# A change to a kernel

A Trainium2 kernel in raw Bass. Each change is traced through the code before it is run; then its result is given, and at the end why.

## The inputs

From the reference program:

~~~python
kernel_name = 'mk_xattn_ffn_d2_seqx_r8_52f7ee'
~~~

The reference program's inputs, by name, type and shape:

~~~text
x: float32 [8, 256, 128]
ctx_1024: float32 [8, 256, 128]
mask_Bx1xSxS2_ik1: int32 [8, 1, 256, 256]
L0_xattn_Wq: float32 [128, 128]
L0_xattn_bq: float32 [128]
L0_xattn_Wk: float32 [128, 128]
L0_xattn_bk: float32 [128]
L0_xattn_Wv: float32 [128, 128]
L0_xattn_bv: float32 [128]
L0_xattn_Wo: float32 [128, 128]
L0_xattn_bo: float32 [128]
L0_ffn_w1: float32 [512, 128]
L0_ffn_conv_w: float32 [512, 1, 3]
L0_ffn_conv_b: float32 [512]
L0_ffn_w2: float32 [128, 512]
L1_xattn_Wq: float32 [128, 128]
L1_xattn_bq: float32 [128]
L1_xattn_Wk: float32 [128, 128]
L1_xattn_bk: float32 [128]
L1_xattn_Wv: float32 [128, 128]
L1_xattn_bv: float32 [128]
L1_xattn_Wo: float32 [128, 128]
L1_xattn_bo: float32 [128]
L1_ffn_router_w: float32 [8, 128]
L1_ffn_fc1_w: float32 [8, 512, 128]
L1_ffn_fc2_w: float32 [8, 128, 512]
~~~

## The kernel

This version passes the check below. Parts that the changes do not touch are left out, as marked.

~~~python
import numpy as np
import concourse.bass as bass
from concourse import mybir
from contextlib import ExitStack
F32 = mybir.dt.float32
F32R = mybir.dt.float32r
BF16 = mybir.dt.bfloat16
I32 = mybir.dt.int32
U32 = mybir.dt.uint32
ALU = mybir.AluOpType
ACT = mybir.ActivationFunctionType
AX = mybir.AxisListType
P = 128
DMA = 16
# ... lines 15 to 50 left out
def build(nc, inp, out):
    NB, S, D = inp["x"].shape
    NT = S // P
    H = 16
    DH = D // H
    SETS, HPS = 4, 4
    HR = P // HPS
    FF = inp["L0_ffn_w1"].shape[0]
    FC = FF // P
    E, EH, _ = inp["L1_ffn_fc1_w"].shape
    EC = EH // P
    GT = 4
    NTT = NB * NT
    NG = NTT // GT
    NTOK = NTT * P
    EARLY_B = NB - 3
    PACK, PACKS = 4, 4
    RING = PACK * PACKS
    EARLY = (EARLY_B * S * 2 // P - (E - 1)) // PACK * PACK
    TILES = NTOK * 2 // P + E - 1
    LATE = TILES - EARLY
    ROW = D + 2
    WR = 3
    SLOTS = ((E - 1) * NTT + TILES + RING - 1) // RING * RING * P
    QSCALE = float(1.0 / np.sqrt(np.float32(DH)))
    assert D == P and DH * H == D and SETS * HPS == H
    with ExitStack() as ctx:
        def sb(name, shape, dt=F32):
            return ctx.enter_context(nc.sbuf_tensor(name, shape, dt))
        def sem(name):
            return ctx.enter_context(nc.semaphore(name))
        ps = ctx.enter_context(nc.psum_tensor("ps", [P, 8, 512], F32))
        BANKS_S = (0, 1)
        BANKS_T = (2, 3, 4)
        BANK_O = (5, 6)
        BANK_M = 7
        BANK_W = (0, 1)
        BANK_X = (2, 3, 4)
# ... lines 89 to 96 left out
        ident = sb("ident", [P, P])
# ... lines 98 to 127 left out
        DA = DH + 1
# ... lines 129 to 149 left out
        r_x = sb("r_x", [P, S])
        bv_wide = r_x[:, :].rearrange("p (l m) -> p l m", l=2)
        rows = sb("rows", [P, 2, 2, NT, ROW])
# ... lines 153 to 156 left out
        r_log = [sb(f"r_log{r}", [P, NT, E]) for r in range(2)]
        r_top = sb("r_top", [P, NT, 8])
        r_idx = sb("r_idx", [P, NT, 8], U32)
        r_gap = sb("r_gap", [P, NT])
        r_pick = sb("r_pick", [P, 2, NT, E])
        r_member = [sb(f"r_member{r}", [P, NT, E], BF16) for r in range(2)]
        r_before = [sb(f"r_before{r}", [P, NT + 1, E], BF16) for r in range(2)]
# ... lines 164 to 170 stand in the diff
        t_limit = sb("t_limit", [1, 2, NTT])
        t_upto = sb("t_upto", [1, E, E])
        t_cmp = sb("t_cmp", [1, E, NTT])
        t_sums = sb("t_sums", [1, E, E])
        t_count = sb("t_count", [1, 2, E])
        t_end = sb("t_end", [1, 2, E])
        t_done = sb("t_done", [1, 3, E])
# ... lines 178 to 180 left out
        t_first = sb("t_first", [1, LATE])
        t_past = sb("t_past", [1, LATE, E - 1])
        t_prod = sb("t_prod", [1, LATE, E - 1])
        t_red = sb("t_red", [1, 2, LATE])
        t_tab = [sb(f"t_tab{w}", [1, 2, LATE], I32) for w in range(2)]
# ... lines 186 to 202 left out
        slots_dram = nc.dram_tensor("slots_dram", (SLOTS, ROW), F32).ap()
# ... lines 204 to 232 left out
        class Att:
            def __init__(self, n):
# ... lines 235 to 240 left out
                self.s_ps, self.s_max = s("s_ps"), s("s_max")
# ... lines 242 to 251 left out
                    return
                self.k_in, self.k_q = s("mask_in"), s("mask_q")
                self.kT_ps, self.kT_sb = s("maskT_ps"), s("maskT_sb")
                self.r_x, self.r_ps, self.r_log = s("router_x"), s("router_ps"), s("router_logits")
                self.r_top = s("router_top")
                self.r_member = s("router_member")
                self.r_gap, self.r_half, self.r_w = s("router_gap"), s("router_tanh"), s("router_weight")
                self.rank_ps, self.rank_sb = s("rank_ps"), s("rank_sb")
                self.slot = s("slot")
                self.rows = s("rows")
                self.scattered = s("scattered")
        ln_pre, ln_a0, ln_f0, ln_a1 = Ln("pre"), Ln("a0"), Ln("f0"), Ln("a1")
        att = [Att("a0"), Att("a1")]
        fa_kept = sem("fa_kept")
        h_ps, h_act = sem("h_ps"), sem("h_act")
        g_ps, g_stat, g_round, g_int = sem("g_ps"), sem("g_stat"), sem("g_round"), sem("g_int")
        gi_ps, gi_sb, fy_ps, fx_new = sem("gi_ps"), sem("gi_sb"), sem("fy_ps"), sem("fx_new")
        t_op, t_ready = sem("t_op"), sem("t_ready")
        landed = [sem(f"landed{s}") for s in range(PACKS)]
        y_out = [sem(f"y_out{s}") for s in range(PACKS)]
        m_xT_ps, m_xT_sb = sem("m_xT_ps"), sem("m_xT_sb")
# ... lines 273 to 278 left out
        def after(b, k):
            return not isinstance(b, int) or b > k
        def bodies(eng, body, part, between={}):
            if part == "head":
                body(-2, 0)
                return
            if part == "tail":
                body(NB + 1, 1)
                return
            if part in ("main 1", "rest 1"):
                for b in range(-1 if part == "main 1" else 0, NB):
# ... lines 290 to 300 left out
        def misc_bank(l, b):
            if l == 1 and isinstance(b, int) and b < 0:
                return BANKS_HEAD[b + 2]
            return BANK_M
# ... lines 305 to 311 left out
        def one(t, b):
            return t[:, bass.ds(b, 1)].rearrange("p o f -> p (o f)")
        def x_tiles(b):
            return x_res[:, bass.ds(b * NT, NT), :]
        def x_tile(b, i):
            return x_res[:, bass.ds(b * NT + i, 1), :].rearrange("p o d -> p (o d)")
# ... lines 318 to 324 left out
        def ln_stats(eng, s, b, produced):
# ... lines 326 to 330 left out
            if s is ln_f0 and b > 0:
# ... lines 332 to 340 left out
        def ln_apply(eng, s, b, add_bias=None):
# ... lines 342 to 347 left out
            if add_bias is not None:
# ... lines 349 to 369 left out
        def xn_transposes(eng, s, b, bank, col, ready):
            eng.wait_ge(*ready)
            for i in range(NT):
                last = eng.transpose(ps[:, bank, col + i * P:col + (i + 1) * P], xn[:, i, :], ident[:, :])
# ... lines 374 to 382 left out
        def max_loads(eng, a, b, r, half):
            eng.wait_ge(a.mT_sb, b * 2 + half + 1)
            for part in range(2):
                eng.dma_start(q_stack[r][part:part + (HPS - 1) * HR + 1:HR, 2 * half:2 * half + 2, :].bitcast(F32),
                              maxT[part * HPS:(part + 1) * HPS, half, :, :]).then_inc(a.m_in[half], DMA)
        def context_load(eng, a, b):
            eng.dma_start(ctx_in[:, :, :], inp["ctx_1024"][bass.ds(b, 1)].rearrange("o (i p) d -> p (o i) d", p=P)
                          ).then_inc(a.ctx_in, DMA)
        def mask_load(eng, a, b):
            m_src = inp["mask_Bx1xSxS2_ik1"][bass.ds(b, 1)]
            eng.dma_start(mask_in[:, :, :], m_src.rearrange("o u (i p) k -> p (o u i) k", p=P)).then_inc(a.k_in, DMA)
        def expert_load(eng, e):
            eng.dma_start(fc_raw[e % 4][:, 0, :].rearrange("p (c d) -> p c d", c=EC),
                          inp["L1_ffn_fc1_w"][e].rearrange("(c p) d -> p c d", p=P)).then_inc(fc_loaded[e % 4], DMA)
            eng.dma_start(fc_raw[e % 4][:, 1, :], inp["L1_ffn_fc2_w"][e]).then_inc(fc_loaded[e % 4], DMA)
        def in_packs(s):
            return len([j for j in range(TILES) if j // PACK % PACKS == s])
# ... lines 400 to 410 stand in the diff
            a = att[l]
            def body(b, r):
                if l == 1 and b == -2:
                    eng.wait_ge(att[0].cT_ps, NB)
                    context_load(eng, a, 0)
                    mask_load(eng, a, 0)
# ... lines 417 to 420 left out
                elif exists(b + 2) and after(b, -1 if l == 1 else -2):
# ... lines 422 to 432 left out
                if exists(b + 2):
                    eng.wait_ge(a.qk_lo, b + 3)
                    if after(b, -1):
# ... lines 436 to 456 left out
            bodies(eng, body, part, between)
        @block.sync
        def _(eng):
# ... lines 460 to 486 left out
            eng.dma_start(slots_dram.rearrange("(p t r) w -> p t (r w)", p=P, r=RING),
# ... lines 488 to 494 left out
            attention_sync(eng, 1, "main 1")
            def rows_load(j, first):
                g = j // PACK
                if g >= PACKS and j % PACK == 0:
                    eng.wait_ge(y_out[g % PACKS], g // PACKS * PACK * DMA)
                eng.dma_start(x_ring[:, j % RING, :], slots_dram[bass.ds(first, P), :]).then_inc(landed[g % PACKS], DMA)
            a = att[1]
            eng.wait_ge(t_ready, 1)
            firsts = table_values(eng, 0, 1)
            eng.wait_ge(a.scattered, EARLY_B * 2 * NT * DMA)
# ... lines 505 to 514 stand in the diff
            for g in range(NG):
                eng.dma_start(y_back[:, g, :, :], y_src[:, :, g * GT * D:(g + 1) * GT * D]).then_inc(landed[g], DMA)
            dst = out.rearrange("b (i p) d -> p (b i) d", p=P)
            for g in range(NG):
                eng.wait_ge(y_added, 2 * g + 2)
                eng.dma_start(dst[:, g * GT:(g + 1) * GT, :], x_res[:, g * GT:(g + 1) * GT, :]).then_inc(out_stored, DMA)
            eng.wait_ge(out_stored, NG * DMA)
        def route_members(eng, t, r):
            a = att[1]
            eng.wait_ge(a.r_top, 3 * t + 3)
            eng.tensor_tensor(r_gap[:, :], r_top[:, :, 0], r_top[:, :, 1], ALU.subtract).then_inc(a.r_gap, 1)
            if after(t, 0):
                eng.wait_ge(a.rank_ps, t)
            eng.tensor_tensor(r_member[r][:, :, :], r_pick[:, 0, :, :], r_pick[:, 1, :, :], ALU.add).then_inc(a.r_member, 1)
            eng.tensor_copy(r_before[r][:, 0, :], r_before[1 - r][:, NT, :])
            eng.wait_ge(a.r_member, t * 3 + 1)
            eng.tensor_tensor(r_before[r][:, 1, :], r_before[1 - r][:, NT, :], r_member[r][:, 0, :], ALU.add
                              ).then_inc(a.r_member, 1)
            eng.wait_ge(a.r_member, t * 3 + 2)
            eng.tensor_tensor(r_before[r][:, 2, :], r_before[r][:, 1, :], r_member[r][:, 1, :], ALU.add
                              ).then_inc(a.r_member, 1)
        def row_copies(eng, t, r):
            a = att[1]
            if after(t, 1):
                eng.wait_ge(a.scattered, (t - 1) * 2 * NT * DMA)
            for k in range(2):
                eng.tensor_copy(rows[:, r, k, :, D].bitcast(I32), ids[:, k, bass.ds(t * NT, NT)])
            eng.wait_ge(ln_a1.xn, t + 1)
            eng.tensor_copy(rows[:, r, 1, :, 0:D], rows[:, r, 0, :, 0:D]).then_inc(a.rows, 1)
        def route_weights(eng, t, r):
            a = att[1]
            eng.wait_ge(a.r_half, t + 1)
            for k in range(2):
                last = eng.tensor_scalar(rows[:, r, k, :, D + 1], r_gap[:, :], (0.5, -0.5)[k], 0.5, ALU.mult, ALU.add)
            last.then_inc(a.r_w, 1)
        def route_slots(eng, t, r):
            a = att[1]
            eng.wait_ge(a.rank_sb, t + 1)
            eng.tensor_tensor(r_place[:, :, :], r_rank[:, 0:NT, :], e_base[:, None, :].to_broadcast([P, NT, E]), ALU.add
                              ).then_inc(a.slot, 1)
# ... lines 555 to 568 stand in the diff
                eng.wait_ge(zero_stored, 3 * DMA)
            eng.wait_ge(a.rows, t + 1)
            eng.wait_ge(a.r_w, t + 1)
            eng.wait_ge(a.slot, t * 7 + 7)
# ... lines 573 to 579 stand in the diff
            slot = j % RING
            eng.wait_ge(m_y_sb, j + 1)
            eng.indirect_dma_start(
                out=y_dram[:, :], out_offset=bass.IndirectOffsetOnAxis(ap=x_ring[:, slot, D:D + 1].bitcast(U32), axis=0),
                in_=x_ring[:, slot, 0:D], in_offset=None, bounds_check=2 * NTOK - 1, oob_is_err=False
            ).then_inc(y_out[j // PACK % PACKS], DMA)
        def moe_gpsimd(eng):
            route_members(eng, NB - 2, 0)
# ... lines 588 to 599 stand in the diff
        def attention_gpsimd(eng, l, part, between={}):
            a = att[l]
            s = (ln_a0, ln_a1)[l]
            def body(b, r):
                if l == 0 and exists(b - 2):
                    quantise_rows(eng, s, b - 2)
                if l == 1 and exists(b + 2):
                    hold(eng, a.k_in, (b + 3) * DMA)
                    if exists(b):
                        hold(eng, a.s_max, (b + 1) * 16)
# ... lines 610 to 614 left out
                if l == 1 and exists(b - 2):
                    route_members(eng, b - 2, r)
                if l == 1 and b == NB - 1:
                    route_weights(eng, b - 2, r)
                    route_slots(eng, b - 2, r)
                    ln_power(eng, s, b - 1)
                    rows_scatter(eng, b - 2, r, (0,))
                    row_copies(eng, b - 1, 1 - r)
                    rows_scatter(eng, b - 2, r, (1,))
# ... lines 624 to 626 left out
                if l == 1 and exists(b - 1):
                    row_copies(eng, b - 1, 1 - r)
                if exists(b + 1):
                    max_parts(b + 1, 1)
                if l == 1 and exists(b - 2):
                    route_weights(eng, b - 2, r)
                    route_slots(eng, b - 2, r)
                    rows_scatter(eng, b - 2, r)
            def max_parts(b, half):
                if after(b, 0):
                    eng.wait_ge(a.mT_ps, b * 2)
                hold(eng, a.s_max, b * 16 + half * 8 + 8)
                src = row_max[:, :, half * 8:half * 8 + 8].rearrange("p i (s j) -> p i s j", j=HPS)
                hi, lo = (max_split[:, :, half, :, part, :] for part in range(2))
# ... lines 641 to 643 left out
            bodies(eng, body, part, between)
        @block.gpsimd
        def _(eng):
            eng.memset(ident[:, :], 0.0).then_inc(const_ready, 1)
            eng.memset(zeros[:, :], 0.0).then_inc(const_ready, 1)
            eng.wait_ge(const_ready, 1)
            eng.affine_select(out=ident[:, :], in_=ident[:, :], compare_op=ALU.not_equal, fill=1.0, base=0,
# ... lines 651 to 704 left out
        def ffn_silu(eng, b, r):
            if after(b, 0):
# ... lines 707 to 711 left out
        def expert_copy(eng, u):
            eng.wait_ge(fc_ps, u + 1)
            eng.activation(experts[:, u * EC * P:(u + 1) * EC * P], ps[:, BANKS_E[u % 3], :], ACT.Copy).then_inc(fc_done, 1)
            if u % 2 == 1 and u // 2 + 4 < E:
                expert_load(eng, u // 2 + 4)
        def context_copy(eng, a, t, bank):
            eng.wait_ge(a.cT_ps, t + 1)
            eng.activation(ctxT[t % 2][:, :], ps[:, bank, 0:S], ACT.Copy).then_inc(a.cT_sb, 1)
        def high_parts(eng, l, bank):
            for w, bias in enumerate((bq[l], bk[l])):
                last = eng.activation(qk_parts[:, 4 * w:4 * w + 2, :],
                                      ps[:, bank, None, w * S:(w + 1) * S].to_broadcast([P, 2, S]),
                                      ACT.Identity, bias=bias[:, 0:1])
            last.then_inc(att[l].qk_hi, 1)
        def max_copy(eng, l, b, half):
            a = att[l]
            eng.wait_ge(a.mT_ps, b * 2 + half + 1)
            if after(b, 0):
# ... lines 730 to 732 left out
            bank = (BANK_M, BANK_O[0])[half]
            eng.activation(maxT[:, half, :, :].rearrange("p s q -> p (s q)"), ps[0:2 * HPS, bank, :],
                           ACT.Copy).then_inc(a.mT_sb, 1)
        def value_copy(eng, l, t):
# ... lines 737 to 742 left out
            eng.activation(v_heads[t % 2][:, :, :, 0:DH],
                           ps[:, BANK_M, 0:NT * D].rearrange("p (i h d) -> p i h d", i=NT, d=DH),
                           ACT.Copy).then_inc(a.v_sb, 1)
        def mask_copy(eng, t):
            a = att[1]
            eng.wait_ge(a.kT_ps, t + 1)
            eng.activation(mask_k[t % 2][:, :, :].rearrange("p k q -> p (k q)"), ps[:, BANK_M, :],
                           ACT.Copy, scale=-1.0 / MASK_A).then_inc(a.kT_sb, 1)
        def ffn_weight_copies(eng, k):
            eng.wait_ge(wT_ps, k + 2)
            bank = (BANK_X + BANK_O)[k]
# ... lines 754 to 757 left out
            eng.activation(dst, ps[:, bank, 0:dst.shape[-1]], ACT.Copy).then_inc(wT_sb, 1)
        def logits_copy(eng, t, r):
            a = att[1]
            eng.wait_ge(a.r_ps, t + 1)
            if after(t, 1):
                eng.wait_ge(a.r_top, 3 * (t - 1))
            eng.activation(r_log[r][:, :, :].rearrange("p i e -> p (i e)"), ps[:, BANK_M, 0:NT * E],
                           ACT.Copy).then_inc(a.r_log, 1)
        def gap_tanh(eng, t):
# ... lines 767 to 778 stand in the diff
            if after(t, 0):
                eng.wait_ge(a.slot, t * 7)
            if t == EARLY_B:
                eng.wait_ge(t_ready, 1)
            eng.activation(r_rank[:, :, :].rearrange("p n e -> p (n e)"), ps[:, BANK_M, S:S + (NT + 1) * E],
                           ACT.Copy).then_inc(a.rank_sb, 1)
        def attention_scalar(eng, l, part, between={}):
            a, at = att[l], AT[l]
            s = (ln_a0, ln_a1)[l]
            def body(b, r):
                for n in range(H):
                    if exists(b):
                        eng.wait_ge(a.t_ps, b * 16 + n + 1)
                        if n % HPS == 0 and (n >= 8 or after(b, 0)):
# ... lines 793 to 795 left out
                    if l == 0 and n == at["a_x"] and exists(b - 2):
                        eng.wait_ge(s.xT, b - 1)
                        eng.activation(one(xnT_all, b - 2), ps[:, BANK_M, 0:S], ACT.Copy).then_inc(s.xs, 1)
                    if l == 1 and n == at["a_log"] and exists(b - 2):
                        logits_copy(eng, b - 2, r)
                    if n == at["a_ctx"] and exists(b + 2):
                        eng.wait_ge(a.cT_ps, b + 3)
                        eng.activation(ctxT[r][:, :], ps[:, misc_bank(l, b), 0:S], ACT.Copy).then_inc(a.cT_sb, 1)
# ... lines 804 to 807 left out
                    if n == at["a_norm"] and exists(b - 1):
                        eng.wait_ge(a.nT_ps, b)
                        eng.activation(o_normT[:, :], ps[:, BANK_O[1], 0:S], ACT.Copy).then_inc(a.nT_sb, 1)
                    if n == at["a_v"] and exists(b + 1):
# ... lines 812 to 816 left out
                        eng.activation(v_heads[1 - r][:, :, :, 0:DH],
                                       ps[:, BANK_M, 0:NT * D].rearrange("p (i h d) -> p i h d", i=NT, d=DH),
                                       ACT.Copy).then_inc(a.v_sb, 1)
                    if n == at["a_qk"] and exists(b + 2):
                        eng.wait_ge(a.qk_ps, b + 3)
                        if after(b, -2):
# ... lines 823 to 834 left out
                        ffn_silu(eng, 0, 0)
                    if l == 1 and n == 12 and exists(b - 2):
                        gap_tanh(eng, b - 2)
                    if n == at["a_out0"] and exists(b):
                        out_copy(b, 0)
                    if n == at["a_max0"] and exists(b + 1):
                        max_copy(eng, l, b + 1, 0)
# ... lines 842 to 848 stand in the diff
                eng.wait_ge(a.pv, b * 4 + 2 * half + 2)
                if after(b, 0):
                    eng.wait_ge(a.oT_ps, b * 2)
                eng.activation(o_raw[:, half, :], ps[:, BANK_O[half], 0:S], ACT.Copy).then_inc(a.o_sb, 1)
            bodies(eng, body, part, between)
        def moe_scalar(eng):
            a = att[1]
            def token_copy(j):
# ... lines 857 to 859 left out
                eng.activation(m_xT[:, j % 2, :], ps[:, BANK_XT, 0:P], ACT.Copy).then_inc(m_xT_sb, 1)
            def silu(j):
# ... lines 862 to 864 left out
                eng.activation(m_h[:, j % 2, :, :].rearrange("p c t -> p (c t)"), ps[:, BANK_W[j % 2], :],
                               ACT.Silu).then_inc(m_act, 1)
            def y_copy(j):
                eng.wait_ge(m_y_ps, j + 1)
                eng.wait_ge(m_xT_ps, j + 1)
                eng.activation(x_ring[:, j % RING, 0:D], ps[:, BANK_Y[j % 2], 0:D], ACT.Copy,
                               scale=x_ring[:, j % RING, D + 1:D + 2]).then_inc(m_y_sb, 1)
            def step(j):
                if j + 2 < TILES:
                    token_copy(j + 2)
                if j + 1 < TILES:
# ... lines 876 to 881 left out
            eng.activation(o_raw[:, 1, :], ps[:, BANK_O[1], 0:S], ACT.Copy).then_inc(a.o_sb, 1)
# ... lines 883 to 886 left out
            eng.activation(o_normT[:, :], ps[:, BANK_O[1], 0:S], ACT.Copy).then_inc(a.nT_sb, 1)
            token_copy(2)
            silu(1)
            y_copy(0)
            gap_tanh(eng, NB - 2)
            token_copy(3)
            silu(2)
# ... lines 894 to 900 stand in the diff
            y_copy(3)
            step(4)
            step(5)
            gap_tanh(eng, NB - 1)
            rank_copy(eng, NB - 1)
            step(6)
            for j in range(7, TILES):
                step(j)
        def ffn_scalar(eng):
            def rounding(b):
                eng.wait_ge(g_stat, b * 5 + 5)
                eng.wait_ge(g_int, b * 2 * NT)
                for i in range(NT):
                    eng.activation(f_round[:, i, :], ps[:, 4 + i, :], ACT.Copy, scale=fa[:, 1, i:i + 1],
                                   bias=ROUND).then_inc(g_round, 1)
            def int_copy(b):
                for i in range(NT):
                    eng.wait_ge(gi_ps, b * NT + NT)
                    eng.wait_ge(fy_ps, b)
                    eng.activation(f_intT[:, i, :, :].rearrange("p c t -> p (c t)"),
                                   ps[:, 6, i * 256:(i + 1) * 256].bitcast(BF16), ACT.Copy).then_inc(gi_sb, 1)
            def xT_copy(b):
                eng.wait_ge(ln_f0.xT, b + 1)
                eng.activation(one(xnT_all, b), ps[:, 6, 0:S], ACT.Copy).then_inc(ln_f0.xs, 1)
# ... lines 925 to 970 left out
        def _(eng):
            eng.wait_ge(wT_ps, 1)
            eng.activation(wq[0][:, :], ps[:, BANK_M, 0:D], ACT.Copy, scale=QSCALE)
            for n, w in enumerate((wk, wv, wo)):
                last = eng.activation(w[0][:, :], ps[:, BANK_M, (n + 1) * D:(n + 2) * D], ACT.Copy)
            last.then_inc(wT_sb, 1)
            eng.wait_ge(bias_loaded, 8 * DMA)
            for l in range(2):
                eng.activation(bq[l][:, :], bq[l][:, :], ACT.Copy, scale=QSCALE).then_inc(bias_ready, 1)
# ... lines 980 to 982 left out
            def pre_copies(half):
                for g in range(half * NB // 4, (half + 1) * NB // 4):
                    eng.wait_ge(ln_pre.xT, g + 1)
                    eng.activation(xnT_all[:, 2 * g:2 * g + 2, :].rearrange("p b t -> p (b t)"), ps[:, g, :],
                                   ACT.Copy).then_inc(ln_pre.xs, 1)
            def second_half():
                pre_copies(1)
                eng.wait_ge(w1_loaded, 4 * DMA)
                eng.activation(wq[1][:, :], w_raw[:, 4, :], ACT.Copy, scale=QSCALE).then_inc(wT_sb, 1)
# ... lines 992 to 1023 left out
        def masked_max(eng, t, n):
# ... lines 1025 to 1033 left out
            last.then_inc(a.s_max, 1)
        def low_parts(eng, l, t, bank):
            a = att[l]
            eng.wait_ge(a.qk_hi, t + 1)
            for w, bias in enumerate((bq[l], bk[l])):
                last = eng.scalar_tensor_tensor(out=qk_parts[:, 2 + w, :], in0=ps[:, bank, w * S:(w + 1) * S],
# ... lines 1040 to 1042 left out
        def attention_vector(eng, l, part, between={}):
            a, at = att[l], AT[l]
            s = (ln_a0, ln_a1)[l]
            def body(b, r):
                for n in range(H):
                    if exists(b + 1):
                        if l == 0:
                            eng.wait_ge(a.s_ps, (b + 1) * 16 + n + 1)
                            eng.tensor_reduce(row_max[:, :, n], ps[:, head_bank(BANKS_S, n)[0], :].rearrange("p (i k) -> p i k", i=NT),
                                              AX.X, ALU.max).then_inc(a.s_max, 1)
# ... lines 1053 to 1065 left out
                    if n == at["d_ln"] and exists(b - 1):
                        if l == 0:
                            ln_apply(eng, s, b - 1)
                        else:
                            ln_rows(eng, b - 1, 1 - r)
                    if l == 0 and n == at["d_quant"] and exists(b - 1):
                        quant_factors(eng, s, b - 1)
            bodies(eng, body, part, between)
        def ln_rows(eng, t, r):
            eng.wait_ge(ln_a1.rstd, t * 2 + 2)
            if after(t, 1):
                eng.wait_ge(att[1].scattered, (t - 1) * 2 * NT * DMA)
            for i in range(NT):
                last = eng.tensor_scalar(rows[:, r, 0, i, 0:D], x_tile(t, i), ln_mv[:, i, 0:1], ln_rstd[:, i:i + 1],
                                         ALU.subtract, ALU.mult)
            last.then_inc(ln_a1.xn, 1)
        def router_top(eng, t, r):
            a = att[1]
            eng.wait_ge(a.r_log, t + 1)
            if after(t, 0):
                eng.wait_ge(a.slot, t * 7)
            for i in range(NT):
# ... lines 1088 to 1098 left out
        def tile_table(eng, part):
            n = (EARLY, LATE)[part]
            base = part * 16
            eng.wait_ge(att[1].rank_sb, (EARLY_B, NB)[part])
            if part == 0:
                eng.wait_ge(consts, 7)
            counts = r_rank[0:1, NT, :]
            eng.tensor_tensor(t_cmp[:, :, :], counts[:, :, None].to_broadcast([1, E, NTT]),
                              t_limit[:, 1 - part, None, :].to_broadcast([1, E, NTT]), ALU.is_gt).then_inc(t_op, 1)
            eng.wait_ge(t_op, base + 1)
            eng.tensor_reduce(t_count[:, part, :], t_cmp[:, :, :], AX.X, ALU.add).then_inc(t_op, 1)
            eng.wait_ge(t_op, base + 2)
            if part == 1:
# ... lines 1112 to 1114 left out
            eng.tensor_tensor(t_sums[:, :, :], t_count[:, part, None, :].to_broadcast([1, E, E]), t_upto[:, :, :],
                              ALU.mult).then_inc(t_op, 1)
            if part == 0:
# ... lines 1118 to 1122 left out
            eng.tensor_reduce(t_end[:, part, :], t_sums[:, :, :], AX.X, ALU.add).then_inc(t_op, 1)
            eng.wait_ge(t_op, base + 5)
            past, prod = t_past[:, 0:n, :], t_prod[:, 0:n, :]
            eng.tensor_tensor(past, t_end[:, part, None, 0:E - 1].to_broadcast([1, n, E - 1]),
# ... lines 1127 to 1132 left out
            eng.tensor_scalar(t_tab[part][:, 0, 0:n], t_red[:, 0, 0:n], float(EW), None, ALU.mult)
            eng.wait_ge(t_op, base + 9)
            if part == 0:
                last = eng.scalar_tensor_tensor(out=t_tab[0][:, 1, 0:n], in0=t_iota[:, 0:n], scalar=float(P),
                                                in1=t_red[:, 1, 0:n], op0=ALU.mult, op1=ALU.add)
            else:
                last = eng.tensor_tensor(t_tab[1][:, 1, 0:n], t_first[:, 0:n], t_red[:, 1, 0:n], ALU.add)
            last.then_inc(t_ready, 1)
            if part == 1:
                return
            eng.tensor_scalar(t_done[:, 0, :], t_end[:, 0, :], float(EARLY), None, ALU.min).then_inc(t_op, 1)
            eng.tensor_tensor(t_done[:, 1, :], t_end[:, 0, :], t_count[:, 0, :], ALU.subtract).then_inc(t_op, 1)
            eng.wait_ge(t_op, 11)
            eng.tensor_scalar(t_done[:, 1, :], t_done[:, 1, :], float(EARLY), None, ALU.min).then_inc(t_op, 1)
# ... lines 1147 to 1150 left out
            eng.tensor_scalar(t_first[:, :], t_iota[:, 0:LATE], t_done[:, 2, 0:1], float(P), ALU.add, ALU.mult).then_inc(t_op, 1)
# ... lines 1152 to 1155 left out
        def moe_vector(eng):
            a = att[1]
            def weight_copy(j):
                if j >= WR:
                    eng.wait_ge(m_up, j - WR + 1)
                eng.tensor_copy(m_w[:, j % WR, :], experts[:, bass.ds(weight_at[j], EH)]).then_inc(m_weights, 1)
            weight_at = list(table_values(eng, 0, 0))
            for j in range(WR):
                weight_copy(j)
            head_norm(eng, 1, NB - 1)
# ... lines 1166 to 1178 stand in the diff
            weight_at += list(table_values(eng, 1, 0))
            for j in range(10, TILES):
                weight_copy(j)
            for g in range(NG):
                eng.wait_ge(landed[g], (in_packs(g) + 1) * DMA)
                part = x_res[:, g * GT:(g + 1) * GT, :].rearrange("p n d -> p (n d)")
                eng.tensor_tensor(part, part, y_back[:, g, 0, :], ALU.add).then_inc(y_added, 1)
                eng.wait_ge(y_added, 2 * g + 1)
                eng.tensor_tensor(part, part, y_back[:, g, 1, :], ALU.add).then_inc(y_added, 1)
        def ffn_vector(eng):
            def keep_factors(b):
                if after(b, 0):
# ... lines 1191 to 1193 left out
            def quant_scale(b):
# ... lines 1195 to 1199 left out
                if after(b, 0):
# ... lines 1201 to 1203 left out
                if after(b, 0):
# ... lines 1205 to 1251 left out
        def _(eng):
# ... lines 1253 to 1275 left out
            def second_half():
# ... lines 1277 to 1279 left out
                eng.tensor_scalar(neg_mask_eye[:, :], ident[:, :], -MASK_A, None, ALU.mult).then_inc(cast_ready, 1)
                eng.tensor_copy(ident_bf[:, :], ident[:, :])
# ... lines 1282 to 1314 left out
        def expert_transposes(eng, u):
# ... lines 1316 to 1323 left out
            for c in range(EC):
                mm = eng.transpose(ps[:, BANKS_E[u % 3], c * P:(c + 1) * P],
                                   fc_raw[e % 4][:, w, c * P:(c + 1) * P], ident[:, :])
            mm.then_inc(fc_ps, 1)
        def context_transposes(eng, a, bank):
            for i in range(NT):
                mm = eng.transpose(ps[:, bank, i * P:(i + 1) * P], ctx_in[:, i, :], ident[:, :])
            mm.then_inc(a.cT_ps, 1)
        def qk_products(eng, l, t, bank):
            xT = xnT_all[:, bass.ds(t, 1), :].rearrange("p o t -> p (o t)")
            eng.matmul(ps[:, bank, 0:S], wq[l][:, :], xT, start=True, stop=True)
            eng.matmul(ps[:, bank, S:2 * S], wk[l][:, :], ctxT[t % 2][:, :], start=True, stop=True).then_inc(att[l].qk_ps, 1)
        def value_products(eng, l, t):
            for i in range(NT):
                mm = eng.matmul(ps[:, BANK_M, i * D:(i + 1) * D], ctxT[t % 2][:, i * P:(i + 1) * P], wv[l][:, :],
                                start=True, stop=True)
            mm.then_inc(att[l].v_ps, 1)
        def mask_transposes(eng, t):
# ... lines 1342 to 1344 left out
            for k in range(NT):
                for i in range(NT):
                    mm = eng.transpose(ps[:, BANK_M, k * S + i * P:k * S + (i + 1) * P],
                                       mask_q[t % 2][:, i, k * P:(k + 1) * P], ident[:, :])
            mm.then_inc(a.kT_ps, 1)
        def max_transposes(eng, l, b, half):
            a = att[l]
            bank = (BANK_M, BANK_O[0])[half]
            eng.wait_ge(a.m_split, b * 2 + half + 1)
            for st in range(2):
                for i in range(NT):
                    mm = eng.transpose(ps[0:2 * HPS, bank, st * S + i * P:st * S + (i + 1) * P],
                                       max_split[:, i, half, st, :, :].bitcast(F32).rearrange("p m j -> p (m j)"),
                                       ident[:, :])
            mm.then_inc(a.mT_ps, 1)
        def scores(eng, l, b, r, n):
# ... lines 1361 to 1364 left out
            bank, back = head_bank(BANKS_S, n)
            if n >= back or after(b, 0):
                eng.wait_ge(a.s_max, b * 16 + n - back + 1)
            for i in range(NT):
                mm = eng.matmul(ps[:, bank, i * S:(i + 1) * S], q_stack[r][:, st, i * P:(i + 1) * P],
                                k_blocks[r][:, st, j, :], start=True, stop=True)
            mm.then_inc(a.s_ps, 1)
        def ffn_hidden(eng, b, r, half):
            if after(b, 1):
# ... lines 1374 to 1382 left out
        def ffn_weight_transposes(eng, k):
            if k == 0:
                eng.wait_ge(f_tern, 9)
            bank = (BANK_X + BANK_O)[k]
            if k < 4:
                w = w1_taps[:, k, :, :] if k < 3 else ffn_raw[:, 1, :, :]
                for c in range(FC):
                    mm = eng.transpose(ps[:, bank, c * P:(c + 1) * P], w[:, c, :], ident[:, :])
            else:
                mm = eng.transpose(ps[:, bank, 0:E], router_raw[:, :], ident[0:E, 0:E])
            mm.then_inc(wT_ps, 1)
        def weighted_v(eng, l, b, r, st):
            a = att[l]
            eng.wait_ge(a.p_sb, b * 16 + st * HPS + HPS)
            if st == 0:
                eng.wait_ge(a.v_sb, b + 1)
                if after(b, 0):
# ... lines 1400 to 1402 left out
            if st == 2 and after(b, 0):
# ... lines 1404 to 1406 left out
            bank, odd = BANK_O[st // 2], st % 2
            for k in range(NT):
                for j in range(HPS):
                    first = DA + (st * HPS + j) * HR - odd * DA
                    mm = eng.matmul(ps[j * HR:(j + 1) * HR, bank, 0:S], v_aug[r][:, k, first:first + HR],
# ... lines 1412 to 1414 left out
        def attention_tensor(eng, l, part, between={}):
# ... lines 1416 to 1418 left out
            M = BANK_M
# ... lines 1420 to 1434 left out
            def shifted(b, r, n):
# ... lines 1436 to 1442 left out
                bank, back = head_bank(BANKS_T, n)
                if n >= back or after(b, 0):
                    eng.wait_ge(a.p_sb, b * 16 + n - back + 1)
                if l == 1:
                    eng.matmul(ps[:, bank, :], neg_mask_eye[:, :], mask_k[r][:, :, :].rearrange("p i k -> p (i k)"),
                               start=True, stop=False)
                for k in range(NT):
                    mm = eng.matmul(ps[:, bank, k * S:(k + 1) * S], k_blocks[r][:, st, j, k * P:(k + 1) * P],
                                    q_stack[r][:, st, :], start=(l == 0), stop=(l == 0 or k == NT - 1))
                mm.then_inc(a.t_ps, 1)
            def extras(b, r, n):
                if l == 0 and isinstance(b, int) and b == -1 and 8 <= n < 13:
                    ffn_weight_transposes(eng, n - 8)
                if l == 0 and isinstance(b, int) and b == NB and n == 2:
                    eng.wait_ge(a.s_max, NB * 16)
# ... lines 1458 to 1464 left out
                if n == at["ctx"] and exists(b + 2):
# ... lines 1466 to 1472 left out
                    context_transposes(eng, a, M)
                if n == at["max1"] and exists(b):
                    if after(b, 0):
                        eng.wait_ge(a.o_sb, b * 2 - 1)
                    max_transposes(eng, l, b, 1)
                if n == at["qk"] and exists(b + 2):
                    eng.wait_ge(a.cT_sb, b + 3)
                    if l == 0:
                        eng.wait_ge(src_ln.xs, NB // 2 if after(b, -2) else NB // 4)
                    else:
                        eng.wait_ge(src_ln.xs, b + 3)
                    xT = xnT_all[:, bass.ds(b + 2, 1), :].rearrange("p o t -> p (o t)")
                    eng.matmul(ps[:, M, 0:S], wq[l][:, :], xT, start=True, stop=True)
                    eng.matmul(ps[:, M, S:2 * S], wk[l][:, :], ctxT[r][:, :], start=True, stop=True).then_inc(a.qk_ps, 1)
                if n == at["v"] and exists(b + 1):
# ... lines 1488 to 1491 left out
                    for i in range(NT):
                        mm = eng.matmul(ps[:, M, i * D:(i + 1) * D], ctxT[1 - r][:, i * P:(i + 1) * P], wv[l][:, :],
                                        start=True, stop=True)
                    mm.then_inc(a.v_ps, 1)
                if l == 0 and n == at["x"] and exists(b - 2):
# ... lines 1497 to 1500 left out
                    xn_transposes(eng, s, b - 2, M, 0, (s.q, (b - 1) * 6))
# ... lines 1502 to 1505 left out
                        eng.wait_ge(a.kT_sb, b + 2)
                    else:
                        eng.wait_ge(*((s.xs, b - 1) if exists(b - 2) else (a.v_sb, b + 2)))
                    max_transposes(eng, l, b + 1, 0)
                if l == 1 and n == at["x"] and exists(b - 1):
                    if exists(b + 1):
# ... lines 1512 to 1520 stand in the diff
                if exists(b - 1):
                    if n == at["outT"]:
                        if exists(b):
                            eng.wait_ge(a.mT_sb, b * 2 + 2)
                        out_transposes(eng, l, b - 1)
                    if n == at["normT"]:
# ... lines 1527 to 1529 left out
            bodies(eng, body, part, between)
        def router_logits(eng, t):
            a = att[1]
            eng.wait_ge(a.r_x, t + 1)
            if after(t, 0):
                eng.wait_ge(a.rank_sb, t)
            for i in range(NT):
                mm = eng.matmul(ps[:, BANK_M, i * E:(i + 1) * E], r_x[:, i * P:(i + 1) * P], routerT[:, :],
                                start=True, stop=True)
            mm.then_inc(a.r_ps, 1)
        def rank_sums(eng, t, r):
            a = att[1]
            eng.wait_ge(a.r_member, t * 3 + 3)
            n = NT * E
            eng.matmul(ps[:, BANK_M, S:S + n + E], ones[:, :], r_before[r][:, :, :].rearrange("p n e -> p (n e)"),
# ... lines 1545 to 1554 stand in the diff
            eng.wait_ge(a.o_sb, t * 2 + 2)
            for i in range(NT):
                for half in range(SETS // 2):
                    mm = eng.transpose(ps[:, BANK_O[1 - i], half * P:(half + 1) * P], o_raw[:, half, i * P:(i + 1) * P],
                                       ident[:, :])
                mm.then_inc(a.oT_ps, 1)
        def norm_transposes(eng, l, t):
            a = att[l]
            eng.wait_ge(a.o_norm, t * 2 + 2)
            for i in range(NT):
                mm = eng.transpose(ps[:, BANK_O[1], i * P:(i + 1) * P], o_norm[:, i, :], ident[:, :])
# ... lines 1566 to 1573 left out
        def moe_tensor(eng):
            a = att[1]
            def tokens(j):
                if j % PACK == 0:
# ... lines 1578 to 1580 left out
                eng.transpose(ps[:, BANK_XT, 0:P], x_ring[:, j % RING, 0:D], ident[:, :]).then_inc(m_xT_ps, 1)
            def up(j):
# ... lines 1583 to 1586 left out
                for c in range(EC):
                    mm = eng.matmul(ps[:, BANK_W[j % 2], c * P:(c + 1) * P], m_w[:, j % WR, c * P:(c + 1) * P],
                                    m_xT[:, j % 2, :], start=True, stop=True)
                mm.then_inc(m_up, 1)
            def down(j):
# ... lines 1592 to 1594 left out
                for c in range(EC):
                    mm = eng.matmul(ps[:, BANK_Y[j % 2], 0:D], m_h[:, j % 2, c, :],
                                    experts[:, bass.ds(weight_at[j] + (EC + c) * P, D)], start=(c == 0), stop=(c == EC - 1))
                mm.then_inc(m_y_ps, 1)
            def step(j):
                if j + 1 < TILES:
                    up(j + 1)
                if j + 2 < TILES:
# ... lines 1603 to 1607 left out
            weight_at = list(table_values(eng, 0, 0))
# ... lines 1609 to 1616 left out
            tokens(2)
            projection(eng, 1, NB - 1)
            down(0)
            up(2)
            tokens(3)
            eng.wait_ge(a.r_log, NB - 1)
            rank_sums(eng, NB - 2, 0)
# ... lines 1624 to 1630 stand in the diff
            down(3)
            step(4)
            step(5)
            eng.wait_ge(a.r_log, NB)
            rank_sums(eng, NB - 1, 1)
            for j in range(6, EARLY - 2):
                step(j)
            eng.wait_ge(t_ready, 2)
            weight_at += list(table_values(eng, 1, 0))
            step(EARLY - 2)
            for j in range(EARLY - 1, TILES):
                step(j)
        def ffn_tensor(eng):
            def act_transposes(b):
                eng.wait_ge(h_act, b + 1)
                for i in range(NT):
                    eng.wait_ge(g_round, b * NT)
                    for c in range(FC):
                        mm = eng.transpose(ps[:, 4 + i, c * P:(c + 1) * P], f_act[:, c, i * P:(i + 1) * P], ident[:, :])
                    mm.then_inc(g_ps, 1)
            def int_transposes(b):
                if b > 1:
                    eng.wait_ge(ln_f0.xs, b - 1)
                for i in range(NT):
                    eng.wait_ge(g_int, b * 2 * NT + NT + i + 1)
                    eng.wait_ge(gi_sb, b * NT)
                    bank = ps[:, 6, i * 256:(i + 1) * 256].bitcast(BF16)
                    for c in range(FC):
                        mm = eng.transpose(bank[:, c * P:(c + 1) * P], f_int[:, i, c * P:(c + 1) * P], ident_bf[:, :])
# ... lines 1660 to 1758 left out
        def _(eng):
            eng.wait_ge(const_ready, 3)
            eng.wait_ge(w_loaded, 4 * DMA)
            for n in range(4):
                mm = eng.transpose(ps[:, BANK_M, n * D:(n + 1) * D], w_raw[:, n, :], ident[:, :])
            mm.then_inc(wT_ps, 1)
            def pre_transposes(half):
                eng.wait_ge(ln_pre.xn, half + 1)
                for g in range(half * NB // 4, (half + 1) * NB // 4):
                    for i in range(2 * NT):
                        mm = eng.transpose(ps[:, g, i * P:(i + 1) * P], xn_all[:, 2 * g * NT + i, :], ident[:, :])
# ... lines 1770 to 1806 left out
~~~

## The check

Each version is built for the chip and then run in the instruction-level simulator with its race detector on. The run must end, and the outputs must be finite and agree with the reference within bounds. A version can fail by a data race, a semaphore race, a deadlock, NaN or inf, wrong values, a read of memory that it has not written, or a refusal by the build. The simulator fills memory that was never written with NaN and refuses most reads of bytes that still belong to an earlier tile. The race detector takes semaphore waits and drains, with what follows from them, as order. Queue order serves between TensorE's matmuls and transposes, except in the row-tile case below; on another engine it does not order a compute instruction's write after an earlier compute instruction's read, whatever the distance. It also counts as data races, when nothing orders them, two engines on one PSUM bank and 32-partition quadrant, reads included; two matmuls from different row tiles of one tiling mode into one bank and quadrant; and two Pool instructions in which different Q7 cores both read or both write the same 16 partitions, the cores being counted from each operand's start partition. A wait on an engine's compute instruction covers its earlier compute instructions. Most reads of SBUF or PSUM bytes last written under another tensor's name are refused, padding included.

## Change 1, to the kernel above

~~~diff
--- before.py
+++ after.py
@@ -164,7 +164,7 @@
         r_rank = sb("r_rank", [P, NT + 1, E])
         r_place = sb("r_place", [P, NT, E])
         r_chosen = sb("r_chosen", [P, 2, NT, E])
-        r_slot = sb("r_slot", [P, 2, NT], U32)
+        r_slot = [sb(f"r_slot{r}", [P, 2, NT], U32) for r in range(2)]
         NR = E + TILES
         t_num = sb("t_num", [1, NR], I32)
         t_iota = sb("t_iota", [1, NR])
@@ -400,11 +400,11 @@
         def pack_landed(j):
             g = j // PACK
             return landed[g % PACKS], (g // PACKS * PACK + min(PACK, TILES - g * PACK)) * DMA
-        def table_values(eng, part, row):
-            n = (EARLY, LATE)[part]
+        def table_values(eng, part, row, first=0, end=None):
+            n = (EARLY, LATE)[part] if end is None else end
             top = ((E - 1) * EW, SLOTS - P)[row]
             _, values = nc.values_load_multi_w_load_instructions(
-                t_tab[part][0:1, row, 0:n], engines=[eng.engine], min_val=0, max_val=top,
+                t_tab[part][0:1, row, first:n], engines=[eng.engine], min_val=0, max_val=top,
                 skip_runtime_bounds_check_because="sums of counts that add up to two for each token")
             return values
         def attention_sync(eng, l, part, between={}):
@@ -505,10 +505,13 @@
             for j in range(EARLY):
                 rows_load(j, firsts[j])
             eng.wait_ge(t_ready, 2)
-            firsts = table_values(eng, 1, 1)
+            firsts = table_values(eng, 1, 1, 0, 2 * PACK)
             eng.wait_ge(a.scattered, NB * 2 * NT * DMA)
-            for j in range(EARLY, TILES):
+            for j in range(EARLY, EARLY + 2 * PACK):
                 rows_load(j, firsts[j - EARLY])
+            firsts = table_values(eng, 1, 1, 2 * PACK)
+            for j in range(EARLY + 2 * PACK, TILES):
+                rows_load(j, firsts[j - EARLY - 2 * PACK])
             for s in range(PACKS):
                 eng.wait_ge(y_out[s], in_packs(s) * DMA)
             y_src = y_dram.rearrange("(k p n) d -> p k (n d)", k=2, p=P)
@@ -555,14 +558,14 @@
             eng.wait_ge(a.slot, t * 7 + 1)
             for k in range(2):
                 eng.tensor_tensor(r_chosen[:, k, :, :], r_pick[:, k, :, :], r_place[:, :, :], ALU.mult).then_inc(a.slot, 1)
-            if after(t, 0):
-                eng.wait_ge(a.scattered, t * 2 * NT * DMA)
             eng.wait_ge(a.slot, t * 7 + 3)
             for n, half in enumerate((E // 2, E // 4, E // 8)):
                 eng.tensor_tensor(r_chosen[:, :, :, 0:half], r_chosen[:, :, :, 0:half], r_chosen[:, :, :, half:2 * half],
                                   ALU.add).then_inc(a.slot, 1)
                 eng.wait_ge(a.slot, t * 7 + 4 + n)
-            eng.tensor_copy(r_slot[:, :, :], r_chosen[:, :, :, 0]).then_inc(a.slot, 1)
+            if after(t, 1):
+                eng.wait_ge(a.scattered, (t - 1) * 2 * NT * DMA)
+            eng.tensor_copy(r_slot[r][:, :, :], r_chosen[:, :, :, 0]).then_inc(a.slot, 1)
         def rows_scatter(eng, t, r, choices=(0, 1)):
             a = att[1]
             if not after(t, 0):
@@ -573,7 +576,7 @@
             for k in choices:
                 for i in range(NT):
                     eng.indirect_dma_start(
-                        out=slots_dram[:, :], out_offset=bass.IndirectOffsetOnAxis(ap=r_slot[:, k, i:i + 1], axis=0),
+                        out=slots_dram[:, :], out_offset=bass.IndirectOffsetOnAxis(ap=r_slot[r][:, k, i:i + 1], axis=0),
                         in_=rows[:, r, k, i, :], in_offset=None, bounds_check=SLOTS - 1, oob_is_err=False
                     ).then_inc(a.scattered, DMA)
         def y_scatter(eng, j):
@@ -588,12 +591,7 @@
             ln_power(eng, ln_a1, NB - 1)
             route_weights(eng, NB - 2, 0)
             route_slots(eng, NB - 2, 0)
-            rows_scatter(eng, NB - 2, 0, (0,))
-            route_members(eng, NB - 1, 1)
-            rows_scatter(eng, NB - 2, 0, (1,))
-            row_copies(eng, NB - 1, 1)
-            route_weights(eng, NB - 1, 1)
-            route_slots(eng, NB - 1, 1)
+            rows_scatter(eng, NB - 2, 0)
             rows_scatter(eng, NB - 1, 1)
             for j in range(TILES):
                 y_scatter(eng, j)
@@ -767,12 +765,12 @@
             a = att[1]
             eng.wait_ge(a.r_gap, t + 1)
             eng.activation(r_gap[:, :], r_gap[:, :], ACT.Tanh, scale=0.5).then_inc(a.r_half, 1)
-        def router_input(eng, t):
+        def router_input(eng, t, bank):
             a = att[1]
             eng.wait_ge(ln_a1.xT, t + 1)
             if after(t, 0):
                 eng.wait_ge(a.r_ps, t)
-            eng.activation(r_x[:, :], ps[:, BANK_M, 0:S], ACT.Copy).then_inc(a.r_x, 1)
+            eng.activation(r_x[:, :], ps[:, bank, 0:S], ACT.Copy).then_inc(a.r_x, 1)
         def rank_copy(eng, t):
             a = att[1]
             eng.wait_ge(a.rank_ps, t + 1)
@@ -842,7 +840,7 @@
                     if l == 1 and n == at["a_mask"] and exists(b + 1):
                         mask_copy(eng, b + 1)
                     if l == 1 and n == at["a_x"] and exists(b - 1):
-                        router_input(eng, b - 1)
+                        router_input(eng, b - 1, BANK_M if b < NB - 1 else BANK_W[1])
                     if l == 1 and n == (at["a_x"] if b < NB - 1 else 12) and exists(b - 2):
                         rank_copy(eng, b - 2)
             def out_copy(b, half):
@@ -894,7 +892,7 @@
             rank_copy(eng, NB - 2)
             y_copy(1)
             step(2)
-            router_input(eng, NB - 1)
+            router_input(eng, NB - 1, BANK_M)
             token_copy(5)
             silu(4)
             logits_copy(eng, NB - 1, 1)
@@ -1166,13 +1164,18 @@
             router_top(eng, NB - 2, 0)
             weight_copy(3)
             residual_stats(eng, 1, NB - 1)
+            ln_rows(eng, NB - 1, 1)
             weight_copy(4)
+            row_copies(eng, NB - 1, 1)
             weight_copy(5)
-            ln_rows(eng, NB - 1, 1)
             weight_copy(6)
             router_top(eng, NB - 1, 1)
+            eng.wait_ge(a.r_w, NB - 1)
+            route_members(eng, NB - 1, 1)
             weight_copy(7)
             weight_copy(8)
+            route_weights(eng, NB - 1, 1)
+            route_slots(eng, NB - 1, 1)
             tile_table(eng, 1)
             weight_copy(9)
             eng.wait_ge(t_ready, 2)
@@ -1512,9 +1515,10 @@
                         eng.wait_ge(a.mT_sb, b * 2 + 3)
                         if exists(b - 2):
                             rank_sums(eng, b - 2, r)
+                        row_transposes(eng, b - 1, 1 - r, M)
                     else:
-                        eng.wait_ge(a.rank_sb, b - 1)
-                    row_transposes(eng, b - 1, 1 - r)
+                        eng.wait_ge(a.s_max, NB * 16)
+                        row_transposes(eng, b - 1, 1 - r, BANK_W[1])
                 if l == 1 and n == 11 and b == NB - 1:
                     eng.wait_ge(a.r_log, b - 1)
                     rank_sums(eng, b - 2, r)
@@ -1545,10 +1549,10 @@
                        start=True, stop=False)
             eng.matmul(ps[:, BANK_M, S:S + n], tri[:, :], r_member[r][:, :, :].rearrange("p n e -> p (n e)"),
                        start=False, stop=True).then_inc(a.rank_ps, 1)
-        def row_transposes(eng, t, r):
+        def row_transposes(eng, t, r, bank):
             eng.wait_ge(ln_a1.xn, t + 1)
             for i in range(NT):
-                mm = eng.transpose(ps[:, BANK_M, i * P:(i + 1) * P], rows[:, r, 0, i, 0:D], ident[:, :])
+                mm = eng.transpose(ps[:, bank, i * P:(i + 1) * P], rows[:, r, 0, i, 0:D], ident[:, :])
             mm.then_inc(ln_a1.xT, 1)
         def out_transposes(eng, l, t):
             a = att[l]
@@ -1624,7 +1628,7 @@
             down(1)
             step(2)
             eng.wait_ge(a.rank_sb, NB - 1)
-            row_transposes(eng, NB - 1, 1)
+            row_transposes(eng, NB - 1, 1, BANK_M)
             up(4)
             tokens(5)
             router_logits(eng, NB - 1)
~~~

### Trace

1. Hunks in order.
 - `r_slot` becomes two U32 tensors, indexed by `r`.
 - `table_values` gains `first` and `end`, slicing `t_tab[part][0:1, row, first:n]`.
 - Sync splits the late row loads into 8 and the rest.
 - `route_slots` drops the wait `a.scattered >= t * 2 * NT * DMA` and adds one for `(t - 1) * 2 * NT * DMA` before the copy into `r_slot[r]`; `rows_scatter` reads `r_slot[r]`.
 - `moe_gpsimd` loses `route_members`, `row_copies`, `route_weights` and `route_slots` for NB-1.
 - `router_input` and `row_transposes` take a bank; at b = NB-1 it is `BANK_W[1]`, bank 1, elsewhere `BANK_M`, bank 7.
 - `moe_vector` runs `ln_rows(NB-1)` earlier and gains the four routines, with a wait on `a.r_w`.
 - The wait on `a.rank_sb` before the transposes at b = NB-1 becomes `a.s_max >= NB * 16`.

2. Sizes. `landed` has PACKS = 4 entries and is indexed by g < NG, and `r_x`, [P, S], holds the 512-column bank read as two S halves, so S = 256 and NT = 2. NG = 4 would give NTT = 16 and NB = 8, which fits `rows_scatter(NB - 2, 0)` needing NB even. Then EARLY_B = 5, TILES = 32 + 7 = 39, EARLY = (20 - 7)//4*4 = 12, LATE = 27. One token block scatters 2*NT = 4 DMAs, 64 counts.

3. Table slices. The first load takes columns 0..7 for j = 12..19, index j - 12. The second takes 8..26, 19 values, for j = 20..38, index j - 20. `t_tab[1]` is not written again after `t_ready` reaches 2. This closes.

4. Vector taking over `a.rows`: can its increment for block 7 stand in for Pool's block 6? `ln_rows(7)` waits `ln_a1.rstd >= 16`, which by its name and place `ln_power(eng, ln_a1, NB - 1)` on Pool supplies (its body is left out). Pool issues that after `row_copies(6)`, so the wait covers it.

5. Other moved semaphores. `router_top(7)` waits `a.slot >= 49`, all of Pool's seven increments for block 6, before Vector adds its own; that wait also covers Pool's reads of `r_chosen`, `r_place` and `r_pick`. `eng.wait_ge(a.r_w, NB - 1)` covers Pool's reads of `r_gap` and its writes of `r_before[0]`. Within Vector, `r_member`, `r_before`, `r_place` and each halving of `r_chosen` have a wait between producer and consumer. The operands are SBUF tensors starting at partition 0. The ids and slots are small integers, below the 2^24 up to which the Trainium skill's VectorE page calls integer operands exact.

6. Deadlock? PE reaches `rank_sums(7)` after `up(6)`, which needs weight copy 6. Vector does that copy, then `router_top(7)` and `route_members(7)`, before `weight_copy(7)`. `gap_tanh(7)` and `rank_copy(7)` then feed Vector's `route_weights` and `route_slots`. `weight_copy(8)` needs only `up(5)`. Moving `ln_rows(7)` ahead of `weight_copy(4)` needs Pool's `ln_power` and the block 5 scatter, neither of which needs `up(4)`. No cycle appears in the printed lines.

7. Bank 1 at b = 7. `eng.wait_ge(a.s_max, NB * 16)` says every score has been reduced by Vector, so bank 1 is free of score traffic. The next writer is `up(1)`, after `router_input(6)`; its guards are left out, and nothing printed shows a conflict.

8. Now `scattered`. It is one semaphore for all scatters, so a threshold identifies its DMAs only if no later DMA is in flight. The Trainium skill's DMA page says that with two DMAs in flight on one semaphore the later one's early completions fill the count, and that only a full count with nothing else mixed in means landed. Does the dropped wait matter in the main loop? In body b the order is `row_copies(b - 1)`, `route_slots(b - 2)`, `rows_scatter(b - 2)`. The copies wait (b - 2)*64. At b = 4 that is 128, and issued so far are blocks 0 and 1, 128 in all. So the wait takes everything issued, and the dropped wait of `route_slots(2)`, also 128, was redundant there. This closes for b up to 6.

9. The last body, b = 7, has another order:
 `route_slots(eng, b - 2, r)`
 `rows_scatter(eng, b - 2, r, (0,))`
 `row_copies(eng, b - 1, 1 - r)`
 `rows_scatter(eng, b - 2, r, (1,))`.
 Here the scatter of block 5 comes before the copies of block 6. At b = 6 `row_copies(5)` waited 4*64 = 256, after which block 4 was scattered, making 320 issued. At b = 7 `route_slots(5)` now waits only (5 - 1)*64 = 256, already true, so nothing says that block 4 has landed. Formerly it waited 5*64 = 320.

10. `rows_scatter(5, r, (0,))` then waits `a.rows >= 6`, `a.r_w >= 6` and `a.slot >= 42`. None of them follows from block 4's scatter completing: the sixth `rows` increment comes from `row_copies(5)`, whose threshold was 256. Two DMAs go out, so up to 352 counts are issued. `row_copies(6)` now waits `scattered >= 320`. Can other increments meet it? Yes: block 5's first DMAs can supply counts while part of block 4 is still in flight. The guarded write is rows[:, 0], which block 4's scatter reads.

11. Could another engine order it? Vector's `ln_rows(6)` also waits 320, but needs `rstd` from `ln_power(eng, s, b - 1)`, and Pool's first two DMAs of block 5 wait on nothing after `ln_rows(6)`. Sync waits `a.scattered` at `EARLY_B * 2 * NT * DMA` = 320 before loading early rows, and is met by the same mixture. `rank_copy(5)` waits `t_ready`, which Vector raises from `rank_sb` alone. No path closes it.

12. The tail repeats it. Pool now issues `rows_scatter(6)` after `route_slots(6)` waited only 5*64 = 320, so block 5 may be in flight together with block 6. Vector's `ln_rows(7)` and `row_copies(7)` wait 6*64 = 384, which block 6's counts can help reach, before overwriting rows[:, 1], which block 5's scatter reads.

13. Weighing. The table split closes on printed waits, and for the moved routines and the bank change nothing printed shows a conflict. The `r_slot` double buffer removed the only line that kept block t-1's scatters complete before block t's began in the last body and the tail. The waits at 320 and 384 can then be met by increments of different DMAs, on the structure of the code whatever the timing. Overwritten rows would be the consequent data race, second in rank, since the semaphore itself is ambiguous first. Forecast: a semaphore race on `scattered`, first around b = NB-1.

Verdict before the run: it fails with a semaphore race (chance of passing: 10 in 100).

### Result

The version failed with a semaphore race.

~~~text
SemaphoreRace: Pool (I-1656) increments semaphore 225:a1_scattered from 320 to 336 and is not ordered after SP (I-10840)'s wait for it >= 320, which can be met by Pool (I-1610) (incremented it to 272), Pool (I-1613) (incremented it to 288), Pool (I-1616) (incremented it to 304), Pool (I-1619) (incremented it to 320) and also by Pool (I-1613) (incremented it to 288), Pool (I-1616) (incremented it to 304), Pool (I-1619) (incremented it to 320) and this update: on hardware the wait may pass after either.
~~~

## Trying a fix

Steps 9 to 11 found it: I-1610 to I-1619 are block 4's scatters, I-1656 is block 5's first, and I-10840 is Sync's wait for 320. `rows_scatter` must itself wait for all earlier blocks; that also mends step 12's tail and leaves the `r_slot` work free.

~~~diff
--- before.py
+++ after.py
@@ -569,5 +569,7 @@
         def rows_scatter(eng, t, r, choices=(0, 1)):
             a = att[1]
-            if not after(t, 0):
+            if after(t, 0):
+                eng.wait_ge(a.scattered, t * 2 * NT * DMA)
+            else:
                 eng.wait_ge(zero_stored, 3 * DMA)
             eng.wait_ge(a.rows, t + 1)
~~~

Block 5 now starts after 320, block 6 after 384 and block 7 after 448, so every new increment follows those that the waits counted. The second call for block 5 repeats 320 harmlessly, since the first call's increments already follow it. Only scatters already issued are awaited, so no cycle arises. What remains is a fault that the first one hid, in Vector's moved routines or in bank 1, whose later guards are left out. Chance of passing: 85 in 100.

The patched version passed the check.

The run confirms order on `a.scattered` and finds no second fault in Vector's moved routines or bank 1; it does not prove each hunk alone, and the patched version was not run on a chip. The patch is a cure. It gives up overlap between successive blocks' scatters, block 7's with block 6's included. "`rows_scatter` must itself wait" is too strong: a wait between `route_slots` and the first scatter also serves, and block 7 needs none, since block 6's wait for 384 already puts its increments after those that every other printed wait below the full 512 counts.

## Why change 1 failed

An increment that a wait did not count is safe if ordered after the wait or after the increments it counted; here it was neither. That is the detector's rule, and the Trainium skill's DMA page reports stale data on trn2 when two DMAs in flight share a semaphore. Before the change, `t * 2 * NT * DMA` in `route_slots` gave that order. A chip could load unlanded slots.

The trace in hindsight. One clause of step 2 is false: `router_input` fills `r_x` from `ps[:, bank, 0:S]`, so it does not hold a 512-column bank, though the sizes that the step gives agree with the message. In step 8, "only if no later DMA is in flight" is stricter than the rule: a later DMA may be in flight if its increments are ordered after the counted ones, as block 5's are in the patched version at the waits for 320. In step 11, "from `rank_sb` alone" is not exact, since `tile_table` also has `eng.wait_ge(consts, 7)` for part 0. Steps 9 to 11 decided it, and step 11 named the pair in the message.

The result supports step 2's inferred NT = 2 and EARLY_B = 5, since 5 * 64 = 320.

The second faults, `rows` overwritten under block 4's or block 5's scatter, are not in the message. In the patched version the waits of `ln_rows` and `row_copies` on `scattered` can no longer be met by the next block's scatters, so they cover those reads.

Step 4 rested on `ln_power`'s unprinted body, step 7 on unprinted guards of `up(1)`. The patched version keeps both places and passes.

To carry over. When a wait on a shared DMA semaphore is loosened, moved or dropped, as when a buffer is doubled, check every other wait on that semaphore: its threshold identifies its DMAs only if no later DMA can add before they have all landed.
